# A change to a kernel

A Trainium2 kernel in raw Bass. Each change is traced through the code before it is run; then its result is given, and at the end why.

## The inputs

From the reference program:

~~~python
kernel_name = 'mk_macaron_d1_jaxref_r4_01ad4f'
~~~

The reference program's inputs, by name, type and shape:

~~~text
L0_attn_hidden_states: float32 [2, 2048, 256]
L0_attn_Wq: float32 [512, 256]
L0_attn_bq: float32 [512]
L0_attn_Wk: float32 [512, 256]
L0_attn_bk: float32 [512]
L0_attn_Wv: float32 [512, 256]
L0_attn_bv: float32 [512]
L0_attn_Wo: float32 [256, 512]
L0_attn_bo: float32 [256]
L0_ffn_w_gate: float32 [704, 256]
L0_ffn_w_up: float32 [704, 256]
L0_ffn_w_down: float32 [256, 704]
~~~

## The kernel

This version passes the check below. Parts that the changes do not touch are left out, as marked.

~~~python
from contextlib import ExitStack
import numpy as np
import concourse.bass as bass
from concourse import mybir
F32 = mybir.dt.float32
F32R = mybir.dt.float32r
ALU = mybir.AluOpType
ACT = mybir.ActivationFunctionType
AX_X = mybir.AxisListType.X
P = 128
BLOCK = 16
SIX = 6.0
# ... lines 13 to 18 left out
def macaron_kernel(nc, x_in, wq, bq, wk, bk, wv, bv, wo, bo, w_gate, w_up, w_down, out):
    T, D = x_in.shape
    I = w_gate.shape[0]
    E = wq.shape[0]
    B = 2
    S = T // B
    NT = T // P
    NS = S // P
    KD = D // P
    KE = E // P
    G = 2 * I
# ... lines 30 to 33 left out
    HK = I // P
    HR = I - HK * P
    NG = S // 512
    QT = 4
    NQ = NT // QT
    HQ = NQ // B
    CH = NS
# ... lines 41 to 43 left out
    NL = D + 2
    ROOT = float(np.sqrt(D))
    SCALE = 1.0 / float(np.sqrt(D))
    LEAD = 4
# ... lines 48 to 51 left out
    with ctx:
        def sb(name, shape, dt=F32, at=ctx):
            return at.enter_context(nc.sbuf_tensor(name, shape, dt))
# ... lines 55 to 66 left out
        nv = sb("nv", [P, KD, NL + D], F32R)
# ... lines 68 to 72 left out
        nmean = sb("nmean", [P, NT])
# ... lines 74 to 120 left out
        k_hi = sb("k_hi", [P, KD, S], F32R, at=att)
        k_lo = sb("k_lo", [P, KD, S], F32R, at=att)
        q_hi = sb("q_hi", [P, KD, QT * P], F32R, at=att)
        q_lo = sb("q_lo", [P, KD, QT * P], F32R, at=att)
        top = sb("top", [P, QT * P], at=att)
        plain = ExitStack()
        s_ring = sb("s_ring", [P, RING, QT * P], at=plain)
        plain.close()
        sb("slots_ahead_of_xk", [P, RING - 4, QT * P], at=plain)
        xk = sb("xk", [P, NS, D], at=plain)
        plain.close()
        sb("slots_ahead_of_xn", [P, RING - 2, QT * P], at=plain)
# ... lines 133 to 139 stand in the diff
        xv = sb("xv", [P, NS, 2 * D], F32R, at=att)
        m2 = sb("m2", [P, QT], at=att)
        mr = sb("mr", [P, QT], at=att)
# ... lines 143 to 147 left out
        bank_b = ps("bank_b", [P, 512])
# ... lines 149 to 154 left out
        dn = bank_b[:, 0:D]
# ... lines 156 to 158 left out
        woT_bank = (bank_b[:], bank2[:, 0, :])
        nv_bank = bank_b[:]
# ... lines 161 to 170 left out
        wc = {k: sem("w_" + k) for k in ("amax", "up", "neg", "inv", "y", "y_pool", "abs", "rnd", "grid", "q", "T", "hi",
                                         "sub", "lo")}
        aw = {k: sem("aw_" + k) for k in ("bcast", "bk", "row", "row_s", "woT", "woT_s", "m", "m_hi", "m_sub", "m_lo", "nv", "nv_hi",
# ... lines 174 to 185 left out
        T_done, hi_done, sub_done, lo_done = sem("T_done"), sem("hi_done"), sem("sub_done"), sem("lo_done")
        vector_lo, late_hi, late_lo = sem("vector_lo"), sem("late_hi"), sem("late_lo")
        dn_done, down_done, x_new, x_last = sem("dn_done"), sem("down_done"), sem("x_new"), sem("x_last")
# ... lines 189 to 192 left out
        xt_done, xvhi_done, xvlo_done, ones_set = sem("xt_done"), sem("xvhi_done"), sem("xvlo_done"), sem("ones_set")
        last_set, half_done, ahi_done, alo_done = sem("last_set"), sem("half_done"), sem("ahi_done"), sem("alo_done")
        asub_done, proj_done = sem("asub_done"), sem("proj_done")
        q_done, qhi_done, qlo_done, xb_done = sem("q_done"), sem("qhi_done"), sem("qlo_done"), sem("xb_done")
        s_done, evac_done, top_done, topT_done, m_done = (sem("s_done"), sem("evac_done"), sem("top_done"),
# ... lines 198 to 201 left out
        phi_done, plo_done, pv_done, ri_done, x_att = (sem("phi_done"), sem("plo_done"), sem("pv_done"),
                                                       sem("ri_done"), sem("x_att"))
# ... lines 204 to 223 left out
        def product_lowers(f, k):
            whole = sum(by_product(0, j) for j in range(-LEAD, NT)) if f else 0
            return whole + sum(by_product(f, j) for j in range(-LEAD, k + 1))
        def whole(f, k):
# ... lines 228 to 238 left out
        def negatives(f, k):
            before = sum(whole(0, j) for j in range(NT)) if f else 0
            return before + sum(whole(f, j) for j in range(k + 1))
# ... lines 242 to 247 left out
        def vector_lowers(f, k):
            whole = sum(by_vector(0, j) for j in range(NT)) if f else 0
            return whole + sum(by_vector(f, j) for j in range(k + 1))
# ... lines 251 to 254 left out
        def yabs_of(f, k, lo, hi):
            return yabs_sb[:, lo:hi] if early(k) or f and (at(k, 0) or at(k, 1)) else yabs[:, lo:hi]
# ... lines 257 to 259 left out
            return (bank5[:, 3:5, :], bank2[:], bank5[:, 2:4, :], bank2[:])[g]
        def query_bank(n, e):
            if e == 0:
# ... lines 263 to 268 stand in the diff
        def sums_slot(m):
            if m == HQ - 1:
                return (CH * HQ + 12) % RING
            return (CH * NQ if m >= NQ - 2 else CH * (m + 2) + 2) % RING
        def sums_hi(m, kd):
            return p_lo[:, sums_slot(m) + kd, :]
        def sums_lo(m, kd):
            return p_lo[:, sums_slot(m) + KD + kd, :]
        def out_bank(m, a):
            if m == NQ - 1:
                return (bank_b[:], bank5[:, 3, :], bank5[:, 4, :], bank5[:, 3, :])[a]
            return (bank2[:, 0, :], bank_b[:])[a % 2]
        def score_buf(n, c):
            return s_ring[:, (CH * n + c) % RING, :]
        def lower_buf(n, c):
            return p_lo[:, (CH * n + c) % RING, :]
        def upper_buf(n, c):
# ... lines 286 to 291 stand in the diff
            return isinstance(c, int) and c == value
        def part(c):
            return 0 if hidden(c) else I, Z if ahead(c) else I
        def weight_groups():
            for j in range(0, GT, 4):
                tiles = range(j, min(j + 4, GT))
                cols = slice(j * P, (tiles[-1] + 1) * P)
# ... lines 299 to 309 left out
        def group_bank(n, hi_dst):
            if n < G1:
                return (bank4[:, 0, :], bank4[:, 1, :], bank_b[:])[n % 3][:, 0:hi_dst.shape[1]]
# ... lines 313 to 353 left out
        def _(pool):
# ... lines 355 to 426 left out
            def value_weights_less_last():
                pool.wait_ge(wv_in, 16)
                nc.gpsimd.tensor_tensor(out=wv_d[:], in0=wv_s[:], in1=wv_s[:, :, D - 1:D].to_broadcast([P, KE, D]),
                                        op=ALU.subtract).then_inc(aw["wv_d"], 1)
# ... lines 431 to 434 left out
            def ffn_step(f):
                def residual(t, par):
                    pool.wait_ge(down_done, (NT - 1) * f + t + 1)
# ... lines 438 to 444 left out
                def scaled_by_pool(k):
                    lo = 0 if whole(f, k) else I
# ... lines 447 to 509 left out
            def p_lower(n, c):
                pool.wait_ge(phi_done, CH * n + c + 1)
                nc.gpsimd.tensor_tensor(out=lower_buf(n, c), in0=score_buf(n, c), in1=upper_buf(n, c).bitcast(F32),
                                        op=ALU.subtract).then_inc(plo_done, 1)
            def add_bias(t):
# ... lines 515 to 520 left out
                nc.gpsimd.tensor_tensor(out=x[:, t, :], in0=x[:, t, :], in1=bias_row[:],
                                        op=ALU.add).then_inc(xb_done, 1)
            def keys_normalised(g):
                pool.wait_ge(o_nmr, NG + g + 1)
                if g:
                    pool.wait_ge(kT_done, NG + g)
                else:
                    pool.wait_ge(pv_done, CH * (HQ - 2) + 12)
                for a in range(4):
                    t = NS + 4 * g + a
# ... lines 531 to 553 stand in the diff
                    if n != HQ and c in (5, 7, 9, 11):
                        add_bias(QT * (n - 1) + (c - 5) // 2)
                    if n == HQ - 1 and c == 14:
                        keys_normalised(0)
                    if n == NQ - 1 and c == 3:
                        inverse_std(n - 3)
                if n == HQ:
                    for a in range(QT):
                        add_bias(QT * (n - 1) + a)
                    for g in range(NG):
                        sum_inputs_normalised(g)
                if n == 1:
                    output_std(NG * B - 1)
                if n == HQ - 1:
                    keys_normalised(1)
                if 3 <= n < NQ - 1:
                    inverse_std(n - 3)
            p_lower(NQ - 1, 0)
            second_ffn(-5, 1)
            for c in range(1, 4):
                p_lower(NQ - 1, c)
# ... lines 575 to 600 left out
        def _(dve):
# ... lines 602 to 638 left out
            def weight_grid(i):
# ... lines 640 to 650 left out
                nc.vector.scalar_tensor_tensor(out=wgrid[:, i % 2, :], in0=wabs_i, scalar=ROUND, in1=wrnd[:],
                                               op0=ALU.max, op1=ALU.subtract).then_inc(wc["grid"], 1)
# ... lines 653 to 666 left out
            def ffn_step(f):
# ... lines 668 to 674 left out
                def scales(k, par):
                    lo, hi = part(k)
# ... lines 677 to 697 left out
                def to_grid(k):
                    lo, hi = part(k)
# ... lines 700 to 709 left out
                    nc.vector.scalar_tensor_tensor(out=grid[:, lo:hi], in0=abs_k, scalar=ROUND,
                                                   in1=rounded[:, lo:hi], op0=ALU.max,
                                                   op1=ALU.subtract).then_inc(grid_done, 1)
                def scaled(k):
                    lo, hi = part(k)
# ... lines 715 to 753 left out
                def lower(k, par):
# ... lines 755 to 759 left out
                    nc.vector.tensor_tensor(out=T_hi[HR:P, par, HK + KD, :], in0=bank[HR:P, HK + KD, :],
                                            in1=T_hi[HR:P, par, HK + KD, :].bitcast(F32),
                                            op=ALU.subtract).then_inc(vector_lo, 1)
                def lower_late(k, par):
                    bank = T_bank(k).rearrange("p a (n t) -> p (a n) t", t=P)
                    dve.wait_ge(late_hi, 2 * f + k - NT + 3)
                    nc.vector.tensor_tensor(out=T_lo[:, par, 0:4, :], in0=bank[:, 0:4, :],
                                            in1=T_hi[:, par, 0:4, :].bitcast(F32),
                                            op=ALU.subtract).then_inc(late_lo, 1)
# ... lines 769 to 771 left out
                    nc.vector.tensor_tensor(out=T_hi[HR:P, par, HK + KD, :], in0=bank[HR:P, HK + KD, :],
                                            in1=T_hi[HR:P, par, HK + KD, :].bitcast(F32),
                                            op=ALU.subtract).then_inc(late_lo, 1)
# ... lines 775 to 824 left out
            def keys_lower(b, g):
                dve.wait_ge(khi_done, b * NG + (g + 1))
                cols = slice(g * 512, (g + 1) * 512)
                nc.vector.tensor_tensor(out=k_lo[:, :, cols], in0=keys_bank(b, g), in1=k_hi[:, :, cols].bitcast(F32),
                                        op=ALU.subtract).then_inc(klo_done, 1)
            def queries_lower(n, e):
                dve.wait_ge(qhi_done, KD * n + e + 1)
# ... lines 832 to 842 stand in the diff
                if kd == 0:
                    dve.wait_ge(pv_done, CH * m + 15)
                nc.vector.tensor_tensor(out=sums_lo(m, kd), in0=sum_bank[:, kd, :],
                                        in1=sums_hi(m, kd).bitcast(F32), op=ALU.subtract).then_inc(alo_done, 1)
# ... lines 847 to 853 stand in the diff
                    other = score_buf(n, 0)
# ... lines 855 to 862 stand in the diff
            def shift_of(n):
                r = r_all[:, QT * n:QT * (n + 1)]
# ... lines 865 to 870 left out
                nc.vector.tensor_tensor(out=shift[:], in0=mr[:], in1=r, op=ALU.subtract).then_inc(sh_done, 1)
            def shifted(n, c):
                dve.wait_ge(spread_done, n + 1)
                dve.wait_ge(evac_done, CH * n + c + 1)
                p = score_buf(n, c)
                nc.vector.tensor_tensor(out=p, in0=p, in1=shift_bank, op=ALU.subtract).then_inc(diff_done, 1)
            def inverse_sum(n, a):
                dve.wait_ge(proj_done, QT * n + a + 1)
                nc.vector.reciprocal(rinv[:, a:a + 1], out_bank(n, a)[:, D + 1:D + 2]).then_inc(ri_done, 1)
            def new_x(n, a):
                t = QT * n + a
                dve.wait_ge(ri_done, t + 1)
                nc.vector.scalar_tensor_tensor(out=x[:, t, :], in0=out_bank(n, a)[:, 0:D], scalar=rinv[:, a:a + 1],
                                               in1=x[:, t, :], op0=ALU.mult, op1=ALU.add).then_inc(x_att, 1)
            def finish(n, *which):
                if which[0] == 0:
                    if n:
                        dve.wait_ge(x_att, QT * n)
                    dve.wait_ge(xb_done, QT * (n + 1))
                inverse_sum(n, which[0])
                for a in which[1:]:
# ... lines 892 to 897 stand in the diff
                for a in range(2 if g == NG - 1 else 4):
                    t = NS + 4 * g + a
                    nc.vector.tensor_scalar(out=xn[:, a, :], in0=x[:, t, :], scalar1=nmean[:, t:t + 1],
# ... lines 901 to 909 left out
            dve.wait_ge(x_new, NT - 1)
            dve.wait_ge(aw["rows_s"], 2)
# ... lines 912 to 920 stand in the diff
                    maximum(n - 1)
                    shift_of(n - 1)
# ... lines 923 to 931 left out
                    finish(n - 2, 0, 1)
# ... lines 933 to 936 left out
                    finish(n - 2, 2, 3)
# ... lines 938 to 946 left out
                    for c in range(8):
                        running_top(n, c)
                        if c + 12 < CH:
                            shifted(n - 1, c + 12)
                    sums_lower(n - 1, 0)
# ... lines 952 to 965 stand in the diff
                queries_lower(n, 0)
                maximum(n - 1)
                shift_of(n - 1)
# ... lines 969 to 976 stand in the diff
                    sums_lower(n - 2, 0)
                    sums_lower(n - 2, 1)
                    running_top(n, 0)
                    running_top(n, 1)
                    shifted(n - 1, 3)
                    finish(n - 2, 0, 1)
                    shifted(n - 1, 4)
                    finish(n - 2, 2, 3)
                    ahead_by, done = 3, 2
                for c in range(done, CH):
                    running_top(n, c)
# ... lines 988 to 994 left out
            n = NQ - 1
# ... lines 996 to 1011 left out
            finish(n - 1, 2, 3)
# ... lines 1013 to 1029 left out
            to_grid(0)
            scaled(1)
            second_product(2)
# ... lines 1033 to 1040 stand in the diff
        def _(act):
            act.wait_ge(half_set, 1)
            nc.scalar.activation(warm[:], mhalf[:, 0:1], ACT.Silu)
            act.wait_ge(ident_done, 1)
            nc.scalar.activation(neg_ident[:], ident[:], ACT.Copy, scale=-1.0).then_inc(neg_set, 1)
            nc.scalar.activation(nv[:, KD - 1, D:NL], ident[:, P - 2:P], ACT.Copy).then_inc(last_set, 1)
            def upper_group(n):
                _, hi_dst, lo_dst, _ = groups[n]
                act.wait_ge(wc["T"], n + 1)
                nc.scalar.activation(hi_dst, group_bank(n, hi_dst), ACT.Copy).then_inc(wc["hi"], 1)
            def lower_group(n):
                _, hi_dst, lo_dst, _ = groups[n]
                act.wait_ge(wc["sub"], n + 1)
                nc.scalar.activation(lo_dst, group_bank(n, hi_dst), ACT.Copy).then_inc(wc["lo"], 1)
# ... lines 1055 to 1097 left out
            def nv_upper():
                act.wait_ge(aw["nv"], KD)
# ... lines 1100 to 1143 left out
            def keys_upper(b, g):
                act.wait_ge(kT_done, b * NG + (g + 1))
                if b:
                    act.wait_ge(s_done, CH * HQ)
# ... lines 1148 to 1153 left out
            def keys_normalised_rest():
                act.wait_ge(o_nmr, 2 * NG)
                act.wait_ge(kT_done, 2 * NG - 1)
# ... lines 1157 to 1160 left out
            def sums_upper(m, kd):
                if kd == 0:
                    act.wait_ge(half_done, m + 1)
                    act.wait_ge(pv_done, CH * m + 14)
                else:
                    act.wait_ge(pv_done, CH * (m + 1))
                if m == NQ - 1:
                    act.wait_ge(proj_done, QT * m)
                nc.scalar.activation(sums_hi(m, kd), sum_bank[:, kd, :], ACT.Copy).then_inc(ahi_done, 1)
            def sums_rest(m, kd):
                act.wait_ge(asub_done, kd + 1)
                nc.scalar.activation(sums_lo(m, kd), sum_bank[:, kd, :], ACT.Copy).then_inc(alo_done, 1)
            def new_statistics(t):
                act.wait_ge(x_att, t + 1 if t < NT - QT else NT)
                statistics(t, NT + t)
            def ffn_step(f):
                def absolute(k):
                    lo, hi = part(k)
                    if last(k):
                        act.wait_ge(y_done, scaled_apart(f, k))
                        nc.scalar.activation(silu[:], z[:, lo:hi], ACT.Abs, scale=ROUND).then_inc(abs_done, 1)
# ... lines 1182 to 1185 left out
                    if f and at(k, 2):
                        act.wait_ge(x_att, NT)
                    if f == 0 and at(k, 0):
                        act.wait_ge(aw["row_s"], 1)
                    nc.scalar.activation(yabs_of(f, k, lo, hi), y[:, lo:hi], ACT.Abs, scale=ROUND).then_inc(abs_done, 1)
                def down_out(t, par):
# ... lines 1192 to 1194 left out
                    nc.scalar.activation(down[:, par, :], dn, ACT.Copy, scale=0.5).then_inc(down_done, 1)
# ... lines 1196 to 1347 left out
            def queries_upper(n):
                if n:
                    act.wait_ge(s_done, CH * n)
                for e in range(KD):
                    act.wait_ge(q_done, KD * n + e + 1)
                    nc.scalar.activation(q_hi[:, e, :], query_bank(n, e), ACT.Identity, bias=bqk[:, e:e + 1],
                                         scale=1.0).then_inc(qhi_done, 1)
            def sum_inputs_upper(b, g):
# ... lines 1356 to 1362 stand in the diff
                nc.scalar.activation(xv[:, 4 * g:4 * g + 4, 0:D - 1], of[:, :, 0:D - 1], ACT.Copy).then_inc(xvhi_done, 1)
            def evacuate(n, c):
                g = CH * n + c
                act.wait_ge(s_done, g + 1)
                if g >= RING:
                    act.wait_ge(pv_done, g - RING + 1)
                if n == HQ and c < 2:
                    act.wait_ge(kT_done, B * NG)
                if n % HQ != 1 and n >= 2 and c == 2:
                    act.wait_ge(proj_done, QT * (n - 1))
                if n == HQ and c == 12:
# ... lines 1374 to 1379 stand in the diff
                p = score_buf(n, c)
                nc.scalar.activation(p, p, ACT.Exp, scale=SCALE).then_inc(exp_done, 1)
            def p_upper(n, c):
                g = CH * n + c
                act.wait_ge(exp_done, g + 1)
                if g >= PR:
                    act.wait_ge(pv_done, g - PR + 1)
                else:
                    act.wait_ge(kT_done, NG)
                    act.wait_ge(xvlo_done, NG)
                nc.scalar.activation(upper_buf(n, c), score_buf(n, c), ACT.Copy).then_inc(phi_done, 1)
# ... lines 1391 to 1393 left out
            for edge, value in ((D, 1.0), (2 * D, 0.0)):
                nc.scalar.activation(xv[:, :, edge - 1:edge], mhalf[:, 0:NS].unsqueeze(2), ACT.Copy,
                                     scale=-2.0 * value).then_inc(ones_set, 1)
            bias_rows()
            sum_inputs_upper(0, 0)
# ... lines 1399 to 1411 left out
            for n in range(1, NQ):
                if n == HQ:
# ... lines 1414 to 1427 left out
                    exponential(n - 1, 6)
                    keys_upper(1, 2)
                    p_upper(n - 1, 6)
                    keys_normalised_rest()
                    exponential(n - 1, 7)
                    p_upper(n - 1, 7)
                    keys_upper(1, 3)
                    for c in range(8, 10):
                        exponential(n - 1, c)
                        p_upper(n - 1, c)
                    for c in range(8):
                        if c + 10 < CH:
                            exponential(n - 1, c + 10)
                            p_upper(n - 1, c + 10)
                        evacuate(n, c)
                        if c in (3, 6):
                            new_statistics(QT * (n - 2) + c // 3 - 1)
                    sums_upper(n - 1, 0)
                    sums_upper(n - 1, 1)
                    evacuate(n, 8)
                    sum_inputs_upper(1, 0)
# ... lines 1449 to 1466 stand in the diff
                    exponential(n - 1, 1)
                    evacuate(n, 0)
                    sums_upper(n - 2, 0)
                    sums_upper(n - 2, 1)
                    p_upper(n - 1, 1)
                    evacuate(n, 1)
                for c in range(0 if n % HQ == 1 else 2, CH):
                    if n == NQ - 1 and c >= 9:
                        evacuate(n, c)
# ... lines 1476 to 1488 stand in the diff
            normalise(0)
            p_upper(n - 1, CH - 1)
            exponential(n, 0)
            absolute(-4)
            p_upper(n, 0)
            normalise(1)
            sums_upper(n - 1, 0)
            exponential(n, 1)
            sums_upper(n - 1, 1)
            p_upper(n, 1)
            for c in range(2, 4):
                exponential(n, c)
                p_upper(n, c)
# ... lines 1502 to 1505 left out
            for c in range(4, 9):
                exponential(n, c)
                p_upper(n, c)
# ... lines 1509 to 1538 left out
        def _(pe):
            def transpose(dst, src):
                return nc.tensor.transpose(dst, src, ident[:])
            def transpose_to(dst, src, first):
                return nc.tensor.matmul(dst, lhsT=src, rhs=ident[:], is_transpose=True, start=first, stop=True,
                                        skip_group_check=True)
# ... lines 1545 to 1558 left out
            def key_query_lower():
                pe.wait_ge(aw["m_hi"], 1)
                nc.tensor.matmul(m_bank, lhsT=neg_ident[:], rhs=m_hi[:].rearrange("p a d -> p (a d)"), start=False,
                                 stop=True, skip_group_check=True).then_inc(aw["m_sub"], 1)
# ... lines 1563 to 1569 left out
            def query_bias():
# ... lines 1571 to 1573 left out
                for n, col in enumerate(cols):
                    last = nc.tensor.matmul(bq_sum[:, n:n + 1], lhsT=col, rhs=one, start=n == 0, stop=True,
                                            skip_group_check=True)
# ... lines 1577 to 1584 left out
            def value_output_product(dt):
# ... lines 1586 to 1588 left out
                product(nv_bank[:, dt * D:(dt + 1) * D], wv_d[:, :, dt * P:(dt + 1) * P], woT,
                        dt == 0).then_inc(aw["nv"], 1)
            def value_output_lower():
                pe.wait_ge(aw["nv_hi"], 1)
                nc.tensor.matmul(nv_bank.rearrange("p (a d) -> p a d", d=D), lhsT=neg_ident[:], rhs=nv[:, :, 0:D],
                                 start=False, stop=True, skip_group_check=True).then_inc(aw["nv_sub"], 1)
# ... lines 1595 to 1599 left out
            def weight_lower(n):
                _, hi_dst, _, _ = groups[n]
                pe.wait_ge(wc["hi"], n + 1)
                nc.tensor.matmul(group_bank(n, hi_dst), lhsT=neg_ident[:], rhs=hi_dst, start=False, stop=True,
                                 skip_group_check=True).then_inc(wc["sub"], 1)
# ... lines 1605 to 1607 left out
            def transpose_group(n):
                srcs, hi_dst, _, pieces = groups[n]
                pe.wait_ge(wc["q"], pieces)
                if n < G1:
                    if n >= 3:
                        pe.wait_ge(wc["lo"], n - 2)
# ... lines 1614 to 1617 left out
                elif n == G1 + 2:
                    pe.wait_ge(wc["lo"], n - 1)
# ... lines 1620 to 1626 left out
            def gate_up(par, part):
                lo, hi = ((0, 512), (512, 1024), (1024, G))[part]
                terms = [(T, kd, w) for kd in range(KD)
# ... lines 1630 to 1637 left out
            def project_down_first(par, dn):
                terms = [(k, half) for k in range(HK) for half in (0, D)]
# ... lines 1640 to 1642 left out
            def project_down_rest(par, dn):
                terms = [(T_hi, HK + KD, HK, half) for half in (0, D)] + [(T_lo, k, k, 0) for k in range(HK)]
# ... lines 1645 to 1648 left out
            def transpose_chain(f, c):
# ... lines 1650 to 1654 left out
                for m, (n, col) in enumerate(cols):
# ... lines 1656 to 1658 left out
            def chain_lower(f, c, par):
                pe.wait_ge(hi_done, number(f, c))
                if hidden(c):
                    for bank in range(2):
                        last = nc.tensor.matmul(bank2[:, bank, :], lhsT=neg_ident[:],
                                                rhs=T_hi[:, par, 4 * bank:4 * bank + 4, :],
                                                start=False, stop=True, skip_group_check=True)
                else:
                    last = nc.tensor.matmul(bank2[:, 1, P:3 * P], lhsT=neg_ident[:],
                                            rhs=T_hi[:, par, HK:HK + KD, :],
                                            start=False, stop=True, skip_group_check=True)
                last.then_inc(sub_done, 1)
            def sums_subtracted(m, kd):
                pe.wait_ge(ahi_done, KD * m + kd + 1)
# ... lines 1673 to 1696 stand in the diff
                else:
                    pe.wait_ge(lo_done, product_lowers(f, k))
            def ffn_step(f):
                def step(c, par):
# ... lines 1701 to 1713 left out
                    if extra and c == 0:
                        transpose_group(G1 + 2)
                        pe.wait_ge(wc["lo"], G1 + 2)
                    if f and c == 0:
                        for kd in range(KD):
                            sums_subtracted(NQ - 1, kd)
                        pe.wait_ge(x_att, NT - QT)
# ... lines 1721 to 1732 left out
                    if f and c == 0:
                        project(NQ - 1, 0, 1, 2)
# ... lines 1735 to 1742 left out
                        weight_lower(G1 + 1)
                    if gated and c >= 0:
                        gate_up(1 - par, 2)
                    if hidden(c):
                        if f and c == 0:
                            project(NQ - 1, 3)
                        if f or c:
                            pe.wait_ge(down_done, (NT - 1) * f + c)
                        else:
                            pe.wait_ge(wc["lo"], len(groups))
                        pe.wait_ge(hi_done, number(f, c))
                        project_down_first(par, dn)
# ... lines 1755 to 1766 left out
                def down_late(par, dn):
                    pe.wait_ge(late_hi, 2 * f + par + 1)
                    if par == 0:
                        pe.wait_ge(down_done, (NT - 1) * f + NT - 2)
# ... lines 1771 to 1776 left out
                def down_late_rest(par, dn):
                    terms = [(T_lo, k, k, 0) for k in range(HK)] + [(T_hi, HK + KD, HK, half) for half in (0, D)]
# ... lines 1779 to 1824 left out
            pe.wait_ge(wc["lo"], G1)
# ... lines 1826 to 1835 left out
            rounds(0, -2)
            def queries(n, *halves):
                b, g = n // HQ, n % HQ
# ... lines 1839 to 1846 stand in the diff
                terms = [(m, kk, kd) for kd in range(KD)
                         for m, kk in ((m_hi, k_hi), (m_hi, k_lo), (m_lo, k_hi))]
                for e in halves or range(KD):
                    if n == 0 and e == 1:
                        pe.wait_ge(x_last, 1)
                    for i, (m, kk, kd) in enumerate(terms):
# ... lines 1853 to 1877 stand in the diff
                last.then_inc(topT_done, 1)
            def spread_shift(n):
                pe.wait_ge(sh_done, n + 1)
                if n:
                    pe.wait_ge(diff_done, CH * n)
                else:
                    pe.wait_ge(klo_done, NG)
                for a in range(QT):
                    last = transpose_to(shift_bank[:, a * P:(a + 1) * P],
                                        shift[:, a:a + 1].to_broadcast([P, P]), a == 0)
                last.then_inc(spread_done, 1)
            def weighted_half(n, c, kd, *parts):
                cols = slice(kd * P, (kd + 1) * P)
                for first in parts:
                    of, p = ((cols, upper_buf(n, c)), (slice(D + kd * P, D + (kd + 1) * P), upper_buf(n, c)),
                             (cols, lower_buf(n, c)))[first]
                    last = nc.tensor.matmul(sum_bank[:, kd, :], lhsT=xv[:, c, of], rhs=p,
                                            start=c == 0 and first == 0, stop=c == CH - 1 and first == 2,
                                            skip_group_check=True)
                if 2 in parts:
                    if kd:
                        last.then_inc(pv_done, 1)
                    elif c == CH - 1:
                        last.then_inc(half_done, 1)
            def wait_weighted(n, c):
                pe.wait_ge(phi_done, CH * n + c + 1)
                if n == 0 and c == 0:
                    pe.wait_ge(xvlo_done, NG)
                    pe.wait_ge(ones_set, 2)
                if n == HQ and c % 4 == 0:
                    pe.wait_ge(xvlo_done, NG + c // 4 + 1)
            def weighted_sum(n, c):
                wait_weighted(n, c)
                for kd in range(KD):
                    if c == 0 and n:
                        pe.wait_ge(alo_done, KD * (n - 1) + kd + 1)
# ... lines 1914 to 1932 left out
            scores(0, 0)
            pe.wait_ge(aw["rows_s"], 2)
            transpose_keys(0, 2)
            scores(0, 1)
            pe.wait_ge(klo_done, 2)
            transpose_keys(0, 3)
            for c in range(2, CH):
                scores(0, c)
# ... lines 1941 to 1953 stand in the diff
                            if c == 0:
                                project(n - 2, 2, 3)
                    for c in range(7):
                        scores(n, c)
                        weighted_sum(n - 1, c + 8)
                    scores(n, 7)
                    weighted_last(n - 1)
                    scores(n, 8)
                    project(n - 1, 0, 1)
                    scores(n, 9)
                    project(n - 1, 2, 3)
                    for c in range(10, CH):
                        scores(n, c)
# ... lines 1967 to 1978 stand in the diff
                            summed += 1
                    elif c == 0:
                        weighted_last(n - 2)
                    elif c == 1:
# ... lines 1983 to 1986 left out
                    elif 3 <= c < CH - 1 and c not in alone:
                        weighted_sum(n - 1, summed)
                        summed += 1
# ... lines 1990 to 1995 stand in the diff
                    weighted_pair(n - 1)
                    queries(n + 1)
                elif n + 1 < NQ:
# ... lines 1999 to 2001 left out
                    spread_shift(n)
                    weighted_sum(n - 1, CH - 2)
            n = NQ - 1
# ... lines 2005 to 2008 left out
            spread_shift(n)
# ... lines 2010 to 2015 left out
            chain_lower(1, -4, 0)
            weighted_sum(n, 2)
# ... lines 2018 to 2023 stand in the diff
            weighted_sum(n, 5)
            transpose_chain(1, -3)
# ... lines 2026 to 2028 left out
            pe.wait_ge(diff_done, CH * NQ)
# ... lines 2030 to 2067 left out
~~~

## The check

Each version is built for the chip and then run in the instruction-level simulator with its race detector on. The run must end, and the outputs must be finite and agree with the reference within bounds. A version can fail by a data race, a semaphore race, a deadlock, NaN or inf, wrong values, a read of memory that it has not written, or a refusal by the build. The simulator fills memory that was never written with NaN and refuses most reads of bytes that still belong to an earlier tile.

## Change 1, to the kernel above

~~~diff
--- before.py
+++ after.py
@@ -133,7 +133,7 @@
         xn = sb("xn", [P, 4, D], at=plain)
         plain.close()
         sb("slots_ahead_of_xt", [P, 14, QT * P], at=plain)
-        xt = sb("xt", [P, 8, D], at=plain)
+        xt = sb("xt", [P, 12, D], at=plain)
         plain.close()
         p_lo = sb("p_lo", [P, RING, QT * P], F32R, at=att)
         p_hi = sb("p_hi", [P, PR, QT * P], F32R, at=att)
@@ -263,6 +263,8 @@
                 return bank5[:, 0, :]
             return bank2[:, 1, :] if n else bank5[:, 1, :]
         def top_bank(n):
+            if n in (0, HQ, NQ - 1):
+                return bank_b[:]
             return bank2[:, 1, :] if n == HQ - 1 else bank5[:, 1, :]
         def keys_input(b, g, a):
             return xn[:, a, :] if b else xk[:, 4 * g + a, :]
@@ -286,6 +288,12 @@
             return p_hi[:, (CH * n + c) % PR, :]
         def score_bank(c):
             return bank5[:, c % 2, :]
+        def xt_group(g):
+            return xt[:, 4 * (g % 3):4 * (g % 3) + 4, :]
+        def from_ring(n, c):
+            return n == 0 and c < CH - 1 or n == HQ and 8 <= c < CH - 1
+        def from_bank_first(n, c):
+            return c == CH - 1 and n in (0, HQ - 1, HQ, NQ - 1)
         def tops(n, c):
             return (CH - 1) * n + c
         def at(c, value):
@@ -531,23 +539,18 @@
                     nc.gpsimd.tensor_scalar(out=xn[:, a, :], in0=x[:, t, :], scalar1=nmean[:, t:t + 1],
                                             scalar2=rstd[:, t:t + 1], op0=ALU.add,
                                             op1=ALU.mult).then_inc(xk2_done, 1)
-            def sum_inputs_lower(g):
-                pool.wait_ge(xvhi_done, g + 1)
-                t = slice(4 * g, 4 * g + 4)
-                nc.gpsimd.tensor_tensor(out=xv[:, t, D:2 * D - 1], in0=xk[:, t, 0:D - 1],
-                                        in1=xv[:, t, 0:D - 1].bitcast(F32), op=ALU.subtract).then_inc(xvlo_done, 1)
             def sum_inputs_normalised(g):
                 if g < 2:
                     pool.wait_ge(pv_done, CH * (HQ - 1) + 14)
+                elif g == 2:
+                    pool.wait_ge(pv_done, CH * HQ)
                 else:
-                    pool.wait_ge(xvlo_done, NG + g - 1)
+                    pool.wait_ge(xvlo_done, NG + 1)
                 for a in range(4):
                     t = NS + 4 * g + a
-                    nc.gpsimd.tensor_scalar(out=xt[:, 4 * (g % 2) + a, :], in0=x[:, t, :], scalar1=nmean[:, t:t + 1],
+                    nc.gpsimd.tensor_scalar(out=xt_group(g)[:, a, :], in0=x[:, t, :], scalar1=nmean[:, t:t + 1],
                                             scalar2=rstd[:, t:t + 1], op0=ALU.add,
                                             op1=ALU.mult).then_inc(xt_done, 1)
-            for g in range(NG):
-                sum_inputs_lower(g)
             for n in range(1, NQ):
                 for c in range(CH):
                     p_lower(n - 1, c)
@@ -832,11 +835,11 @@
                 nc.vector.scalar_tensor_tensor(out=q_lo[:, e, :], in0=query_bank(n, e), scalar=bqk[:, e:e + 1],
                                                in1=q_hi[:, e, :].bitcast(F32), op0=ALU.add,
                                                op1=ALU.subtract).then_inc(qlo_done, 1)
-            def sum_inputs_lower(g):
-                dve.wait_ge(xvhi_done, NG + g + 1)
+            def sum_inputs_lower(b, g):
+                dve.wait_ge(xvhi_done, NG * b + g + 1)
                 t = slice(4 * g, 4 * g + 4)
-                of = slice(4 * (g % 2), 4 * (g % 2) + 4)
-                nc.vector.tensor_tensor(out=xv[:, t, D:2 * D - 1], in0=xt[:, of, 0:D - 1],
+                of = xt_group(g) if b else xk[:, t, :]
+                nc.vector.tensor_tensor(out=xv[:, t, D:2 * D - 1], in0=of[:, :, 0:D - 1],
                                         in1=xv[:, t, 0:D - 1].bitcast(F32), op=ALU.subtract).then_inc(xvlo_done, 1)
             def sums_lower(m, kd):
                 dve.wait_ge(ahi_done, KD * m + kd + 1)
@@ -847,7 +850,10 @@
             def running_top(n, c):
                 if c == 0:
                     return
-                dve.wait_ge(evac_done, CH * n + c + 1)
+                if from_bank_first(n, c):
+                    dve.wait_ge(s_done, CH * n + c + 1)
+                else:
+                    dve.wait_ge(evac_done, CH * n + c + 1)
                 if c == 1:
                     if n:
                         dve.wait_ge(topT_done, n)
@@ -855,8 +861,8 @@
                 else:
                     dve.wait_ge(top_done, tops(n, c) - 1)
                     other = top[:]
-                nc.vector.tensor_tensor(out=top[:], in0=score_bank(c) if n else score_buf(n, c), in1=other,
-                                        op=ALU.max).then_inc(top_done, 1)
+                nc.vector.tensor_tensor(out=top[:], in0=score_buf(n, c) if from_ring(n, c) else score_bank(c),
+                                        in1=other, op=ALU.max).then_inc(top_done, 1)
             def maximum(n):
                 dve.wait_ge(topT_done, n + 1)
                 nc.vector.reduce_max(m2[:], top_bank(n).rearrange("p (a k) -> p a k", k=P), AX_X).then_inc(m_done, 1)
@@ -892,6 +898,17 @@
                     inverse_sum(n, a)
                     new_x(n, a - 1)
                 new_x(n, which[-1])
+            def finish_last(n):
+                dve.wait_ge(x_att, QT * n)
+                dve.wait_ge(xb_done, QT * (n + 1))
+                inverse_sum(n, 0)
+                inverse_sum(n, 1)
+                new_x(n, 1)
+                new_x(n, 0)
+                inverse_sum(n, 2)
+                new_x(n, 2)
+                inverse_sum(n, 3)
+                new_x(n, 3)
             def keys_normalised(g):
                 dve.wait_ge(o_nmr, NG + g + 1)
                 dve.wait_ge(kT_done, NG + g)
@@ -912,9 +929,15 @@
             for t in range(QT):
                 row_term(t)
             row_terms_whole(0)
+            sum_inputs_lower(0, 0)
             keys_lower(0, 2)
+            running_top(0, 1)
             keys_lower(0, 3)
-            for c in range(1, CH):
+            running_top(0, 2)
+            for g in range(1, NG):
+                sum_inputs_lower(0, g)
+                running_top(0, g + 2)
+            for c in range(NG + 2, CH):
                 running_top(0, c)
             for n in range(1, NQ):
                 if n == HQ:
@@ -952,14 +975,15 @@
                     sums_lower(n - 1, 1)
                     running_top(n, 8)
                     finish(n - 1, 0, 1)
+                    sum_inputs_lower(1, 0)
                     running_top(n, 9)
-                    sum_inputs_lower(0)
                     finish(n - 1, 2, 3)
+                    sum_inputs_lower(1, 1)
                     running_top(n, 10)
-                    sum_inputs_lower(1)
+                    sum_inputs_lower(1, 2)
                     running_top(n, 11)
                     running_top(n, 12)
-                    sum_inputs_lower(2)
+                    sum_inputs_lower(1, 3)
                     for c in range(13, CH):
                         running_top(n, c)
                     continue
@@ -969,8 +993,6 @@
                 queries_lower(n, 1)
                 shifted(n - 1, 0)
                 shifted(n - 1, 1)
-                if n == HQ + 1:
-                    sum_inputs_lower(3)
                 ahead_by, done = 2, 0
                 if n % HQ != 1:
                     shifted(n - 1, 2)
@@ -1033,8 +1055,7 @@
             to_grid(1)
             scales(2, 0)
             second_lower(0, 0)
-            finish(n, 0, 1, 2)
-            finish(n, 3)
+            finish_last(n)
             second_product(3)
             ffn_rounds(second_ffn, 1)
         @block.scalar
@@ -1356,7 +1377,7 @@
                 if b:
                     act.wait_ge(xt_done, 4 * (g + 1))
                     act.wait_ge(pv_done, CH * HQ)
-                    of = xt[:, 4 * (g % 2):4 * (g % 2) + 4, :]
+                    of = xt_group(g)
                 else:
                     act.wait_ge(xk_done, 4 * (g + 1))
                     of = xk[:, 4 * g:4 * g + 4, :]
@@ -1374,6 +1395,8 @@
                     act.wait_ge(proj_done, QT * n)
                 if n == HQ + 1 and c == 0:
                     act.wait_ge(xvlo_done, 2 * NG)
+                if from_bank_first(n, c):
+                    act.wait_ge(top_done, tops(n, c))
                 nc.scalar.activation(score_buf(n, c), score_bank(c), ACT.Copy).then_inc(evac_done, 1)
             def exponential(n, c):
                 act.wait_ge(diff_done, CH * n + c + 1)
@@ -1449,18 +1472,15 @@
                     evacuate(n, 9)
                     sum_inputs_upper(1, 1)
                     evacuate(n, 10)
-                    new_statistics(QT * (n - 2) + 2)
+                    sum_inputs_upper(1, 2)
                     evacuate(n, 11)
                     evacuate(n, 12)
-                    sum_inputs_upper(1, 2)
+                    sum_inputs_upper(1, 3)
                     evacuate(n, 13)
                     evacuate(n, 14)
                     evacuate(n, 15)
-                    new_statistics(QT * (n - 2) + 3)
                     continue
                 queries_upper(n)
-                if n == HQ + 1:
-                    sum_inputs_upper(1, 3)
                 if n % HQ != 1:
                     exponential(n - 1, 0)
                     p_upper(n - 1, 0)
@@ -1476,13 +1496,19 @@
                         exponential(n - 1, c)
                         if c != 13 and c < CH - 1:
                             p_upper(n - 1, c if c < 13 else c - 1)
+                    elif c < 2:
+                        exponential(n - 1, c)
+                        evacuate(n, c)
+                        p_upper(n - 1, c)
                     else:
                         exponential(n - 1, c)
                         p_upper(n - 1, c)
                         evacuate(n, c)
                     if n == 1 and c in (4, 7):
                         statistics(NT - 2 + (c - 4) // 3, NT - 2 + (c - 4) // 3)
-                    if n >= 2 and c in (4, 7, 10, 13):
+                    if n == HQ + 1 and c >= 4 and c % 2 == 0:
+                        new_statistics(QT * (n - 2) - 2 + (c - 4) // 2)
+                    elif n >= 2 and n != HQ + 1 and c in (4, 7, 10, 13):
                         new_statistics(QT * (n - 2) + (c - 4) // 3)
             n = NQ - 1
             p_upper(n - 1, CH - 2)
@@ -1673,24 +1699,27 @@
                 nc.tensor.matmul(sum_bank[:, kd, :], lhsT=neg_ident[:], rhs=sums_hi(m, kd), start=False, stop=True,
                                  skip_group_check=True).then_inc(asub_done, 1)
             def project(m, *which):
-                pe.wait_ge(ahi_done, KD * (m + 1))
-                pe.wait_ge(alo_done, KD * (m + 1))
                 if m == 0:
                     pe.wait_ge(last_set, 1)
                     pe.wait_ge(down_done, NT - 1)
-                for a in which:
-                    if m == NQ - 1:
-                        pe.wait_ge(x_att, QT * m + (a if a == 3 else 0))
-                    elif m or a >= 2:
-                        pe.wait_ge(x_att, QT * m + a - 1)
-                    q = slice(a * P, (a + 1) * P)
-                    terms = [(sums_hi, 1, 0, NL), (sums_lo, 1, 0, NL), (sums_hi, 1, NL, NL + D),
-                             (sums_hi, 0, 0, D), (sums_lo, 0, 0, D), (sums_hi, 0, NL, NL + D)]
-                    for i, (part, kd, lo, hi) in enumerate(terms):
-                        last = nc.tensor.matmul(out_bank(m, a)[:, 0:hi - lo], lhsT=part(m, kd)[:, q],
-                                                rhs=nv[:, kd, lo:hi], start=i == 0, stop=i == len(terms) - 1,
-                                                skip_group_check=True)
-                    last.then_inc(proj_done, 1)
+                for kd in range(KD):
+                    whole = m == NQ - 1 or kd == KD - 1
+                    pe.wait_ge(ahi_done, KD * (m + 1) if whole else KD * m + kd + 1)
+                    pe.wait_ge(alo_done, KD * (m + 1) if whole else KD * m + kd + 1)
+                    for a in which:
+                        if kd == 0 and m == NQ - 1:
+                            pe.wait_ge(x_att, QT * m + (1 if a == 3 else 0))
+                        elif kd == 0 and (m or a >= 2):
+                            pe.wait_ge(x_att, QT * m + a - 1)
+                        q = slice(a * P, (a + 1) * P)
+                        width = NL if kd == KD - 1 else D
+                        terms = [(sums_hi, 0, width), (sums_hi, NL, NL + D), (sums_lo, 0, width)]
+                        for i, (part, lo, hi) in enumerate(terms):
+                            last = nc.tensor.matmul(out_bank(m, a)[:, 0:hi - lo], lhsT=part(m, kd)[:, q],
+                                                    rhs=nv[:, kd, lo:hi], start=kd == 0 and i == 0,
+                                                    stop=kd == KD - 1 and i == 2, skip_group_check=True)
+                        if kd == KD - 1:
+                            last.then_inc(proj_done, 1)
             def wait_lowered(f, k):
                 if by_vector(f, k):
                     pe.wait_ge(vector_lo, vector_lowers(f, k))
@@ -1839,8 +1868,8 @@
                 pe.wait_ge(klo_done, b * NG + g + 1)
                 if n == HQ:
                     pe.wait_ge(m_done, HQ)
-                elif n == 1:
-                    pe.wait_ge(evac_done, CH - 1)
+                elif n and n % HQ == 1:
+                    pe.wait_ge(evac_done, CH * n - 1)
                 elif n:
                     pe.wait_ge(top_done, tops(n - 1, CH - 2))
                 cols = slice(g * QT * P, (g + 1) * QT * P)
@@ -1853,25 +1882,43 @@
                         last = nc.tensor.matmul(query_bank(n, e), lhsT=m[:, kd, e * P:(e + 1) * P],
                                                 rhs=kk[:, kd, cols], start=i == 0, stop=i == len(terms) - 1)
                     last.then_inc(q_done, 1)
-            def scores(n, c):
-                pe.wait_ge(qlo_done, KD * n + 1 if c == 0 else KD * (n + 1))
+            def scores_half(n, c, kd):
+                if c < 2:
+                    pe.wait_ge(qlo_done, KD * n + kd + 1)
+                t = slice(c * P, (c + 1) * P)
+                for i, (kk, q) in enumerate(((k_hi, q_hi), (k_hi, q_lo), (k_lo, q_hi))):
+                    last = nc.tensor.matmul(score_bank(c), lhsT=kk[:, kd, t], rhs=q[:, kd, :],
+                                            start=kd == 0 and i == 0, stop=kd == KD - 1 and i == 2,
+                                            skip_group_check=True)
+                if kd == KD - 1:
+                    last.then_inc(s_done, 1)
+            def wait_scores(n, c):
                 pe.wait_ge(klo_done, NG + NG if n >= HQ else c // 4 + 1)
-                if c == 1 and n and n != HQ:
+                if c == 1 and n % HQ == 1:
+                    pe.wait_ge(evac_done, CH * n)
+                elif c == 1 and n and n != HQ:
                     pe.wait_ge(m_done, n)
                 if c >= 2:
                     pe.wait_ge(evac_done, CH * n + c - 1)
-                if c >= 3 and n:
+                if c >= 3 and not from_ring(n, c - 2):
                     pe.wait_ge(top_done, tops(n, c - 2))
-                t = slice(c * P, (c + 1) * P)
-                terms = [(kk, q, kd) for kd in range(KD)
-                         for kk, q in ((k_hi, q_hi), (k_hi, q_lo), (k_lo, q_hi))]
-                for i, (kk, q, kd) in enumerate(terms):
-                    if c == 0 and i == 3:
-                        pe.wait_ge(qlo_done, KD * (n + 1))
-                    last = nc.tensor.matmul(score_bank(c), lhsT=kk[:, kd, t], rhs=q[:, kd, :],
-                                            start=i == 0, stop=i == len(terms) - 1)
-                last.then_inc(s_done, 1)
+            def scores(n, c):
+                wait_scores(n, c)
+                for kd in range(KD):
+                    scores_half(n, c, kd)
+            def scores_pair(n):
+                wait_scores(n, 0)
+                scores_half(n, 0, 0)
+                spread_shift(n - 1)
+                wait_scores(n, 1)
+                scores_half(n, 1, 0)
+                scores_half(n, 0, 1)
+                scores_half(n, 1, 1)
             def transpose_top(n):
+                if n == 0:
+                    pe.wait_ge(down_done, NT - 1)
+                elif n in (HQ, NQ - 1):
+                    pe.wait_ge(x_att, QT * (n if n == HQ else n - 1))
                 pe.wait_ge(top_done, tops(n, CH - 1))
                 for a in range(QT):
                     last = transpose_to(top_bank(n)[:, a * P:(a + 1) * P], top[:, a * P:(a + 1) * P], a == 0)
@@ -1941,13 +1988,13 @@
             queries(1, 0)
             transpose_top(0)
             queries(1, 1)
-            spread_shift(0)
             for n in range(1, NQ):
                 if n == HQ:
                     project(n - 2, 0, 1)
                     for g, last_c in ((1, 3), (2, 6), (3, 8)):
                         pe.wait_ge(klo_done, NG + g)
-                        pe.wait_ge(qlo_done, KD * (n + 1))
+                        if g == 1:
+                            pe.wait_ge(qlo_done, KD * n + 1)
                         transpose_keys(1, g)
                         for c in range({1: 0, 2: 3, 3: 6}[g], last_c):
                             weighted_sum(n - 1, c)
@@ -1967,12 +2014,14 @@
                     queries(n + 1, 0)
                     transpose_top(n)
                     queries(n + 1, 1)
-                    spread_shift(n)
                     continue
                 alone = SCORES_ALONE.get(n, ())
                 summed = 0
+                if n % HQ == 1:
+                    scores_pair(n)
                 for c in range(CH):
-                    scores(n, c)
+                    if n % HQ != 1 or c >= 2:
+                        scores(n, c)
                     if n % HQ == 1:
                         if 2 <= c < CH - 1:
                             weighted_sum(n - 1, summed)
@@ -1990,6 +2039,7 @@
                 if n == HQ - 1:
                     weighted_sum(n - 1, CH - 4)
                     transpose_top(n)
+                    pe.wait_ge(evac_done, CH * HQ)
                     transpose_keys(1, 0)
                     weighted_sum(n - 1, CH - 3)
                     spread_shift(n)
@@ -2018,6 +2068,7 @@
             project(n - 1, 2, 3)
             weighted_sum(n, 3)
             wait_lowered(1, -4)
+            pe.wait_ge(evac_done, CH * NQ)
             gate_up(0, 0)
             gate_up(0, 1)
             weighted_sum(n, 4)
~~~

### Trace

1. The hunks in order, without judgement.
   - `xt` grows from 8 to 12 rows; SBUF.
   - `top_bank` gives `bank_b` for n in (0, HQ, NQ-1).
   - New helpers: `xt_group`, `from_ring`, `from_bank_first`.
   - Pool: `sum_inputs_lower` is removed, and `sum_inputs_normalised` gets new waits (`pv_done`, `xvlo_done`).
   - DVE: `sum_inputs_lower(b, g)` handles both halves. `running_top` reads the ring or the bank. `finish_last` replaces `finish(n, 0, 1, 2)` and `finish(n, 3)`.
   - ACT: `sum_inputs_upper`, evacuation and statistics are reordered. `evacuate` gains a `top_done` wait.
   - PE: `project` becomes kd-major, and its wait for a == 3 changes. `queries` waits change. `scores` splits into halves with `scores_pair`. `spread_shift` moves. `evac_done` waits are added.

2. Sizes. `nv_bank` is 512 wide and holds two D blocks, so D = 256 and KD = 2. The index pattern (c to 15, four groups of 512) fits CH = 16, NG = 4, NQ = 8, HQ = 4, NT = 32. RING is not printed. The four slots of `sums_slot` fit with RING = 22: m = 6, 7 give 128 % 22 = 18..21, and m = 3 gives 76 % 22 = 10..13. A slot is 2 KiB.

3. Does the larger `xt` meet another tile? Twelve rows of 1 KiB take slots 14..19. `xn` starts at RING-2 = 20, and the m = 3 sums end at 13, so they abut. Groups 0 and 1 (slots 14..17) hold g = 58..61 of the ring, and `pv_done` 62 frees them. Group 2 (slots 18, 19) holds g = 62, 63, and `pv_done` 64 frees it. Group 3 reuses group 0 after `xvlo_done` 5, which follows both readers of group 0. The next ring use is g = 80 (n = 5, c = 0), behind `act.wait_ge(xvlo_done, 2 * NG)`. Closed on that reading of RING.

4. Can block HQ deadlock? ACT runs evacuate 8, upper(1,0), 9, upper(1,1), 10, upper(1,2), 11, 12, upper(1,3), 13. DVE runs top 8, finish(3, 0, 1), lower(1,0), top 9, finish(3, 2, 3), lower(1,1), top 10, lower(1,2), 11, 12, lower(1,3), 13. Pool's group 3 waits only for lower(1,0). Scores 10 to 15 do not wait for tops 8 to 13, since `from_ring(4, 8..14)` is true. Evacuate 12 wants `proj_done` 16, and `project(3, 2, 3)` precedes scores 10. No cycle.

5. Does evacuate(n, 15) wait in a ring with `running_top(n, 15)`? The top now waits `s_done`, and the evacuation waits `top_done`. scores(n, 15) needs evacuate(n, 13), and its top wait where not from the ring, both earlier. For n = 3, ACT reaches evacuate(3, 15) after exp(2, 15), whose shift DVE issues first with `ahead_by` 3. The two reads of the bank are ordered. For n = 0, DVE also needs `sum_inputs_upper(0, 1..3)` to stand before evacuate(0, 15) on ACT; those lines are left out.

6. `top_bank` in `bank_b`. For n = 0 PE waits `down_done` 31. For n = 4 it waits `x_att` 16, so `project(3, 1)` and `(3, 3)` have been read. For n = 7 it waits `x_att` 24. The later `project(6, ...)` needs `ahi_done`. ACT issues `sums_upper(6, 0)` after p_upper(7, 0), hence after `spread_shift(7)`, hence after `maximum(7)` has read `bank_b`. Closed.

7. `scores_pair`. `query_bank(n, 0)` is written after `evac_done` 16n-1, so c = 14 is out, and its top reads the ring. Scores 1 waits `evac_done` 16n, so bank5[1] is free. The two open groups sit in bank5[0] and bank5[1], so one group's start flag cannot clear the other's bits: the Trainium skill (PSUM) makes the zero region one bank times the quadrants. evacuate(1, 0) and (1, 1) take slots 16 and 17, before `xk` at 18, and p_upper(0, 0) waits `xvlo_done` 4 before later slots. Closed.

8. `project` arithmetic. The first matmul, kd = 0, i = 0, clears the bank's bits and writes 256 columns. kd = 1 with width NL = 258 accumulates on 0..255 and overwrites 256..257, whose bits are clear. The six products equal the old six. With `which` = (0, 1) the open groups lie in bank2[0] and `bank_b`; for m = 7 and (0, 1, 2) they lie in three banks. Closed.

9. `project(7, 3)` and its new wait. `out_bank(7, a)` is (bank_b, bank5[3], bank5[4], bank5[3]). The old wait was `QT * m + (a if a == 3 else 0)` = 31: under `finish(n, 0, 1, 2)`, new_x 0, 1 and 2 were complete. The new wait is `QT * m + (1 if a == 3 else 0)` = 29. `finish_last` runs `new_x(n, 1)` first, so 29 does free bank5[3] for a = 3. That use closes.

10. Did the old count of 31 also protect something else? After `project(NQ - 1, 3)` PE runs `pe.wait_ge(down_done, (NT - 1) * f + c)` = 31, `pe.wait_ge(hi_done, number(f, c))`, then `project_down_first(par, dn)`. The printed binding is `dn = bank_b[:, 0:D]`. `new_x(7, 0)` reads `out_bank(7, 0)[:, 0:D]`, the same `bank_b` columns, and in `finish_last` it comes after `new_x(n, 1)`, as `x_att` 30. At count 29 it may still be pending.

11. Do the remaining waits order it? `down_done` 31 on f = 1, c = 0 counts only the first feed-forward pass. `hi_done` for chain 0 comes from ACT. DVE's `second_lower(0, 0)`, which subtracts chain 0's T_hi, is issued before `finish_last`, so the upper part appears to precede every new_x of block 7. ACT's visible waits for `x_att` NT belong to `absolute` of k = 2 and to `new_statistics` for the last block, both later in the pipeline. In `project(7, 0, 1, 2)` the matmuls into `bank_b` precede the reads. `project(7, 3)` waits `alo_done`, `ahi_done` and `x_att` 29 only. Its matmuls take time, which makes a good value likely, but time is not an order.

12. Left-out lines (1640-1642 within `project_down_first`, 1701-1713 in `step`) might hold a wait or another `dn`. The printed ones show the bank as `bank_b`, with `x_att` 31 as its only visible guard before. The Trainium skill (PSUM) makes TensorE write against VectorE read on one bank and quadrant a collision, so a semaphore is needed.

13. The rest. `new_x(7, 1)` waits `ri_done` 30, given by the two reciprocals before it. `new_statistics` for the last block waits NT, so the changed order is harmless there. The added `evac_done` 128 before `gate_up` adds order.

14. Forecast. The main fault is the write of `dn` into `bank_b` by PE against the DVE read in `new_x(7, 0)`, unordered once the wait falls from 31 to 29; a race detector would report it. A weaker risk is the unseen ACT order for n = 0. A pass would require a hidden wait in step c = 0 of the second feed-forward pass.

Verdict before the run: it fails with a data race (chance of passing: 27 in 100).

### Result

The version failed with a data race.

~~~text
PsumBankConflict: PSUM bank conflict (core 0): PE WRITE(bank_b) and the earlier DVE READ(bank_b) both use PSUM bank 7, partitions 0-31, and nothing orders them: the earlier instruction is DVE instruction #817 and engine PE is only synchronized with DVE instructions through #816.
Prior Instruction I-3706 : DVE TensorScalarPtr wait:S[ri_done]>=29 out=[dt.float32@x_set+7168:[[8192, 128], [1, 256]]] in=[dt.float32@bank_b_set:[[512, 128], [1, 256]], dt.float32@rinv_set:[[4, 128], [1, 1]], dt.float32@x_set+7168:[[8192, 128], [1, 256]]] op0=AluOpType.mult reverse0=False op1=AluOpType.add reverse1=False apply_transpose=False is_tensor_scalar_addr=False is_scalar_tensor_tensor=True is_tensor_tensor_scan=False negate_second_output=False  update:S[x_att]++1
Current Instruction I-11897 :  PE Matmult wait:S[hi_done]>=41 out=[dt.float32@bank_b_set:[[512, 128], [1, 256]]] in=[dt.float32r@wd_hl_set:[[3072, 128], [1, 256]], dt.float32r@T_hi_set:[[2048, 128], [1, 128]]] start_tensor_calc=True stop_tensor_calc=False tile_size=(128, 128) tile_position=(0, 0) 
~~~

## Trying a fix

Step 10 found it: DVE #817 is `new_x(7, 0)` (`ri_done` 29, `x_set+7168`, `x_att` 30), #816 is `new_x(7, 1)` at 29, and the PE write is `project_down_first`. Waiting for 31 after `project(NQ - 1, 3)` also waits for `new_x(7, 2)`, which reads bank5[4].

~~~diff
--- before.py
+++ after.py
@@ -1776,4 +1776,5 @@
                         if f and c == 0:
                             project(NQ - 1, 3)
+                            pe.wait_ge(x_att, NT - 1)
                         if f or c:
                             pe.wait_ge(down_done, (NT - 1) * f + c)
~~~

The count 31 includes `new_x(7, 0)`, so the write of `dn` is ordered after its read, while `project(NQ - 1, 3)` keeps its earlier start at 29. `new_x(7, 2)` needs only `proj_done` 31, which `project(NQ - 1, 0, 1, 2)` supplies, so the wait cannot close a cycle there. PE writes after this point regain the old bound. The remaining risk is a second fault, likely in a left-out line, that the first one hid. Chance of passing: 85 in 100.

The patched version passed the check.

The pass confirms that a wait after `project(NQ - 1, 3)` closes the reported pair; the patched version was not run on a chip. It cures the fault but adds more order than the pair needs: a wait for 30 would cover it. It also orders the down projection after `new_x(7, 2)`. The try says that `new_x(7, 2)` needs only `proj_done` 31. It also stands behind the wait for `xb_done` 32 in `finish_last`, but so does `new_x(7, 1)`, for which PE waits already, so that adds no cycle. No run shows that bank5[4] needs that order.

## Why change 1 failed

Before the change, the wait for 28 + 3 = 31 under `finish(n, 0, 1, 2)` freed `bank_b` for the down projection as well as bank5[3].

The deciding rule is the PSUM page's of the Trainium skill: TensorE writing and VectorE reading one bank and quadrant at once is a collision, not arbitrated. On a chip an overlap gives a `PSUM_COLLISION` error and mostly wrong data for the read; a write landing first would also replace the values still to be read.

The trace in hindsight. The forecast was right, and by the real cause. Steps 9 and 10 decided it. Step 2's RING = 22 is an inference, not printed. Step 11 leaned on the unseen bodies of `second_lower` and the chain; the message settles that `hi_done` gives no order here. Step 12's doubt about hidden lines is settled too: no hidden wait ordered the pair. Step 5's doubt over ACT's order for n = 0 is settled for the simulator, since the patched version differs from the failing one only by the added wait.

To carry over. When a change reorders the instructions that increment a counting semaphore, or lowers a wait on it, list every later instruction on the waiting engine that leaned on the old count, here `dn` in `bank_b`, besides the instruction directly behind the wait.
